# A change to a kernel

A Trainium2 kernel in raw Bass. Each change is traced through the code before it is run; then its result is given, and at the end why.

## The inputs

The reference program's inputs, by name, type and shape:

~~~text
x: float32 [4, 1024, 256]
ctx_1024: float32 [4, 77, 256]
L0_ffn_gate_w: float32 [16, 256]
L0_ffn_gate_b: float32 [16]
L0_ffn_We1: float32 [16, 256, 128]
L0_ffn_be1: float32 [16, 128]
L0_ffn_We2: float32 [16, 128, 256]
L0_ffn_be2: float32 [16, 256]
L0_ffn_We3: float32 [16, 256, 128]
L0_ffn_be3: float32 [16, 128]
L0_ffn_ws1: float32 [256, 256]
L0_ffn_bs1: float32 [256]
L0_ffn_ws2: float32 [256, 256]
L0_ffn_bs2: float32 [256]
L0_ffn_ws3: float32 [256, 256]
L0_ffn_bs3: float32 [256]
~~~

## The kernel

This version passes the check below. Parts that the changes do not touch are left out, as marked.

~~~python
import concourse.bass as bass
from concourse import mybir
ALU = mybir.AluOpType
ACT = mybir.ActivationFunctionType
AX = mybir.AxisListType
# ... lines 6 to 11 stand in the diff
CTX = 77
KC = D // P
CH = S // QUAD
# ... lines 15 to 17 left out
NT = (CTX + LANES - 1) // 2
# ... lines 19 to 21 left out
BACK = 64
PICK = 7
KR = BACK + NT
RUN = CH * (CTX + 1)
SEG = CH * (NT + LANES)
TILES = B * S // P
TOK = B * S
E = 16
G = 4
I = 128
MS = 2
# ... lines 33 to 39 stand in the diff
PW = 3 * B * XW // PICK
DUMP = 2 * TOK
# ... lines 42 to 45 left out
GT = 8
LAG = 2
# ... lines 48 to 50 left out
def build(nc, x, ctx, gate_w, gate_b, we1, be1, we2, be2, we3, be3, ws1, bs1, ws2, bs2, ws3, bs3, out):
# ... lines 52 to 54 left out
        return nc.alloc_psum_tensor(name, shape, dt)
    def sem(name):
# ... lines 57 to 67 stand in the diff
    def place(name, shape, dt=F32, at=None):
        cursor = top if at is None else at
        off = cursor[0]
        cursor[0] = off + size(shape, dt)
        assert cursor[0] <= nc.sbuf_usable_end, (name, cursor[0])
        return nc.alloc_sbuf_tensor_at(name, shape, dt, offset=off)
    ident = place("ident", [P, P])
# ... lines 75 to 77 left out
    sm = place("sm", [P, 10, CH])
# ... lines 79 to 87 left out
    xk = place("xk", [P, TILES, XW])
    w13_at = top[0]
    w13 = place("w13", [P, KC, E, WD])
    w2_at = top[0]
    w2 = place("w2", [P, E, WD])
    cost = place("cost", [P, CTX, CH], at=[w2_at])
    sw1 = place("sw1", [P, KC, MS * I])
    sw3 = place("sw3", [P, KC, MS * I])
    sw2 = place("sw2", [P, MS, D])
    sb1 = place("sb1", [P, MS])
# ... lines 98 to 104 stand in the diff
    ids = place("ids", [P, TILES])
    slot = place("slot", [P, 2, TILES], I32)
    wt = place("wt", [P, 2, TILES])
    etab = place("etab", [P, SLOT_TILES], I32)
    first_row = place("first_row", [P, E])
    lanes = place("lanes", [P, 8])
    landed = place("landed", [P, 8], I32)
    fill_row = place("fill_row", [P, E], I32)
    idx = place("idx", [P, 8], I32)
# ... lines 114 to 117 left out
    ctx_mean = place("ctx_mean", [CTX, B])
    low = top[0]
# ... lines 120 to 126 stand in the diff
    split_row = (split_at - r_at) // (4 * W)
    M = place("M", [P, NT, W])
    cst = place("cst", [P, NT, W])
    f_at = top[0]
    F = place("F", [P, NT, W])
    v_at = top[0]
    V = place("V", [P, NT + 1, W], BF16)
    A = place("A", [P, NT + 1, W], BF16)
    raw_at = top[0]
    raw = place("raw", [P, 2, NT, CH])
    xT = place("xT", [P, 2, KC, 4, P])
# ... lines 138 to 146 stand in the diff
    pick = place("pick", [CTX, KR], BF16, at=[pick_at])
    assert pick_at + size([CTX, KR], BF16) <= raw_at
    inv = place("inv", [P, CTX, CH], at=[f_at])
    rest = place("rest", [P, CTX, CH], at=[m_at])
    cursor = [low]
# ... lines 152 to 175 left out
    mask = place("mask", [P, 2, NT, CH], BF16, at=[r_at])
    maskU = place("maskU", [P, KR, CH], BF16, at=[raw_at])
    maskT = place("maskT", [KR, TILES, P], BF16, at=[m_at])
    cursor = [low]
# ... lines 180 to 183 left out
    gs, gk, gp = (place(n, [P, GT, G], at=cursor) for n in ("gs", "gk", "gp"))
# ... lines 185 to 211 stand in the diff
    silu_at = cursor[0]
    silu = place("silu", [P, 2, MS, 512], at=cursor)
    assert cursor[0] <= front_end, (cursor[0], front_end)
# ... lines 215 to 222 stand in the diff
    back = [place(f"back{g}", [P, 4, 2, D], at=cursor) for g in range(2)]
    assert cursor[0] <= prev_at
    back += [place("back2", [P, 4, 2, D], at=[low]), place("back3", [P, 4, 2, D], at=[r_at])]
    assert low + size([P, 4, 2, D], F32) <= r_at
    cursor = [w13_at]
    back += [place(f"back{g}", [P, 4, 2, D], at=cursor) for g in range(4, 8)]
    psT = [[ps(f"psT{h}{c}", [P, 4, P]) for c in range(KC)] for h in range(2)]
    psD = [ps(f"psD{h}", [P, 4, P]) for h in range(2)]
    psC = [ps(f"psC{i}", [P, 512]) for i in range(2)]
    psA = [psC[c][:, 0:B * CTX] for c in range(KC)]
    psM = psD[1][:, :, :].rearrange("p a b -> p (a b)")[:, 0:B * CTX]
    psS = psC[0][:, 384:384 + CTX]
    psG = psC[0][:, 464:464 + E]
    psW = psD[0][:, 0, 0:KC * E].rearrange("p (c e) -> p c e", c=KC)
    psQ = psC[1][0:CTX, 0:B * E].rearrange("i (b e) -> i b e", b=B)
    psL = psD[0][:, :, :].rearrange("p a b -> p (a b)").rearrange("p (t e) -> p t e", e=E)
# ... lines 239 to 245 stand in the diff
    def ys(u):
        return (ys_near, ys_far)[u % 8 // 4][:, u % 4, :]
    spare = psD[0][:, :, :].rearrange("p a b -> p (a b)")
# ... lines 249 to 258 left out
    def live(i, c):
        return not isinstance(i, int) or 0 <= 8 * i + c < SLOT_TILES
    def head(i, c):
        return isinstance(i, int) and 8 * i + c < 0
# ... lines 263 to 329 left out
    biases_loaded = sem("biases_loaded")
    expert_weights_loaded = sem("expert_weights_loaded")
    filled = sem("filled")
    fill_ready = sem("fill_ready")
# ... lines 334 to 347 left out
    ids_staged = sem("ids_staged")
# ... lines 349 to 364 left out
    x_gated = sem("x_gated")
# ... lines 366 to 378 stand in the diff
    silu_done = sem("silu_done")
# ... lines 380 to 385 left out
    etab_ready = sem("etab_ready")
    shared_small = sem("shared_small")
    tail_in = [sem(f"tail_in{i}") for i in range(8)]
# ... lines 389 to 394 stand in the diff
    passed = sem("passed")
# ... lines 396 to 400 left out
    def ends_out(b, lo, hi):
        at = PAD + b * (QUAD * RUN - PAD) + CH * lo
        dst = bass.AP(tensor=cost_skew.tensor, offset=at, ap=[[RUN, QUAD], [HALF + 2 * PAD * b, 2], [1, (hi - lo) * CH]])
# ... lines 404 to 427 left out
        return bass.AP(tensor=t, offset=lo * CH, ap=[[CTX * CH, P], [(CTX - hi - lo) * CH, 2], [1, (hi - lo) * CH]])
    with nc.Block() as block:
        @block.sync
        def _(sp):
            sp.dma_start(ctx_sb[:, :, :], ctx.rearrange("b i d -> i b d")).then_inc(ctx_loaded, 16)
            for g in range(4):
                sp.dma_start(xk[:, 8 * g:8 * g + 8, 0:D], x_rows[:, 8 * g:8 * g + 8, :]).then_inc(x_loaded[g], 16)
# ... lines 435 to 468 left out
            sp.dma_start(gb[:, :], gate_b.partition_broadcast(P)).then_inc(shared_small, 16)
# ... lines 470 to 476 stand in the diff
                sp.dma_start(mask_skew[:, :, lo:hi, :].rearrange("p s t k -> p s (t k)"),
                             mask[:, :, lo:hi, :].rearrange("p s t k -> p s (t k)")).then_inc(mask_out, 16)
                for rows in MASK_READS:
                    if rows[0] == lo:
                        sp.wait_ge(mask_out, 16 * (part + 1))
                        for h in range(2 if lo else 1):
                            for b in range(B):
                                sp.dma_start(*mask_rows(b, h, *rows)).then_inc(mask_in, 16)
            sp_row = [sp.alloc_register(f"sp_row{u}") for u in range(8)]
            sp.wait_ge(fill_rows_ready, 1)
# ... lines 487 to 502 stand in the diff
            sp.wait_ge(spare_filled, 16 * SPARE_TILES)
            sp.wait_ge(filled, 16 * E)
            sp.wait_ge(scattered[0], 32 * (GT - LAG) * (TILES // GT))
            sp.wait_ge(scattered[1], 32 * LAG * (TILES // GT))
            for u in range(8):
                load_slots(0, u)
            with sp.Fori(1, SLOT_TILES // 8) as i:
# ... lines 510 to 520 left out
            sp.wait_ge(h_ready, 2 * EARLY)
            for g in range(4):
                load_results(g)
            sp.wait_ge(y_done, SLOT_TILES)
            for g in range(4, 8):
                load_results(g)
            for g in range(7):
                sp.wait_ge(combined, g + 1)
                sp.dma_start(out_rows[:, 4 * g:4 * g + 4, :], xk[:, 4 * g:4 * g + 4, 0:D]).then_inc(out_done, 16)
            for j in range(2):
                sp.wait_ge(z_used, 2 * 7 + j + 1)
                sp.dma_start(out_rows[:, 28 + 2 * j:30 + 2 * j, :], xk[:, 28 + 2 * j:30 + 2 * j, 0:D]).then_inc(out_done, 16)
            for u in range(8):
                sp.wait_ge(res_out[u], 16 * len(range(u, SLOT_TILES, 8)))
            sp.wait_ge(out_done, 16 * 9)
        @block.gpsimd
        def _(pool):
            pool.memset(zeros[:, :], 0.0).then_inc(zeros_ready, 1)
            pool.memset(ident[:, :], 0.0).then_inc(pool_step, 1)
            pool.memset(ones[:, :], 1.0)
            pool.memset(eps[:, :], EPS)
            pool.memset(tiny[:, :], 1e-30).then_inc(fill_ready, 1)
            pool.memset(mean_w[:, :], 1.0 / D).then_inc(const_ready, 1)
            pool.wait_ge(pool_step, 1)
            pool.affine_select(out=ident[:, :], in_=ident[:, :], compare_op=ALU.not_equal, fill=1.0, base=0,
                               pattern=[[-1, P]], channel_multiplier=1).then_inc(const_ready, 1)
# ... lines 547 to 551 left out
            pool.affine_select(out=before[:, :], in_=before[:, :], compare_op=ALU.is_gt, fill=0.0, base=0,
                               pattern=[[1, P]], channel_multiplier=-1).then_inc(const_ready, 1)
            pool.affine_select(out=low_e[:, :, :], in_=low_e[:, :, :], compare_op=ALU.is_gt, fill=0.0, base=0,
                               pattern=[[1, G], [-1, G]], channel_multiplier=0).then_inc(const_ready, 1)
# ... lines 556 to 559 left out
            pool.iota(first_row[:, :], [[RG, E]], base=0, channel_multiplier=0,
                      allow_small_or_imprecise_dtypes=True).then_inc(const_ready, 1)
            for n, (lo, each) in enumerate(((0, TOK // (P // 2)), (P // 2, P // (P // 2)))):
                pool.wait_ge(const_ready, 7 + n)
                pool.iota(base_e[lo:lo + P // 2, :], [[each, E]], base=0, channel_multiplier=0,
                          allow_small_or_imprecise_dtypes=True).then_inc(const_ready, 1)
            pool.wait_ge(const_ready, 9)
            pool.iota(ids[:, :], [[2, TILES]], base=0, channel_multiplier=2 * TILES,
# ... lines 568 to 575 stand in the diff
            pool.tensor_copy(ctx_rest[:, :, :], ctx_sb[:, :, :])
            pool.tensor_copy(ctx_split[:, 0, :, 0:D], ctx_sb[:, :, :]).then_inc(split_step, 1)
# ... lines 578 to 588 left out
            for lo, hi, base, step in ((0, BACK, 0, -1), (BACK, KR, 1 - CTX, 1)):
                pool.affine_select(out=pick[:, lo:hi], in_=pick[:, lo:hi], compare_op=ALU.not_equal, fill=1.0, base=base,
                                   pattern=[[step, hi - lo]], channel_multiplier=1).then_inc(pick_ready, 1)
# ... lines 592 to 607 left out
            pool.iota(tile_no[:, :], [[1, SLOT_TILES]], base=0, channel_multiplier=0,
                      allow_small_or_imprecise_dtypes=True).then_inc(tables_ready, 1)
# ... lines 610 to 615 stand in the diff
            h_by = {9: 1, 28: 4, 42: 6, 47: 7, 48: 8, 54: 9, 56: 10, 62: 11}
            z_by = {19: 1, 34: 3, 35: 4, 50: 5, 51: 6, 58: 7, 60: 8}
# ... lines 618 to 624 stand in the diff
                        pool.wait_ge(gathered, gathered_by[k])
                    if k in turned_by:
# ... lines 627 to 629 left out
                    if k in h_by:
                        pool.wait_ge(h_ready, h_by[k])
# ... lines 632 to 639 stand in the diff
                    ins = pool.tensor_scalar(diag[:, w, u, :], ident[:, :], wt[:, w, TILES - 4 + u:TILES - 3 + u], None,
                                             ALU.mult)
            ins.then_inc(diag_ready, 1)
            def send(i, u):
                pool.wait_ge(y_read, 8 * i + u + 1)
                if not isinstance(i, int) or 8 * i + u + 4 <= SLOT_TILES:
                    pool.wait_ge(h_done, 8 * i + u + 4)
                pool.sem_inc(passed, 1)
                pool.indirect_dma_start(
                    out=results, out_offset=bass.IndirectOffsetOnAxis(ap=idx[:, u:u + 1], axis=0),
# ... lines 650 to 657 left out
        def _(act):
# ... lines 659 to 661 left out
            for c in range(KC):
                act.activation(ctxT[:, c, :, :].rearrange("p b i -> p (b i)"), psA[c], ACT.Copy,
                               scale=2.0).then_inc(ctxT_ready, 1)
# ... lines 665 to 674 left out
            def inverse_std(h):
                s = slice(CH // 2 * h, CH // 2 * (h + 1))
                act.wait_ge(var_ready, h + 1)
                act.activation(sm[:, 3, s], sm[:, 2, s], ACT.Ln).then_inc(log_ready, 1)
                act.wait_ge(log_ready, h + 1)
                act.activation(sm[:, 1, s], sm[:, 3, s], ACT.Exp, scale=-0.5).then_inc(std_ready, 1)
            def scaled(n):
                act.wait_ge(dist_ready, n + 1)
                act.wait_ge(norm_ready, n // 4 + 1)
                for k in range(4 * n, 4 * n + 4):
                    ins = act.activation(cost[:, :, k], psD[n % 2][:, k % 4, 0:CTX], ACT.Identity,
                                         scale=sm[:, 1, k:k + 1], bias=sm[:, 9, k:k + 1])
# ... lines 687 to 689 left out
            act.activation(gwT[:, :, :], psW, ACT.Copy).then_inc(gate_ready, 1)
            copy_turned(1)
            act.wait_ge(aa_spread, 1)
            act.activation(aa_row[:, :], psS, ACT.Copy).then_inc(row_ready, 1)
# ... lines 694 to 701 left out
            for part in range(len(PARTS)):
# ... lines 703 to 707 left out
                act.activation(r, c, ACT.Ln, bias=tiny[:, :]).then_inc(logged, 1)
                act.wait_ge(logged, part + 1)
                act.activation(r, r, ACT.Exp, scale=-0.5).then_inc(inverted, 1)
            def skewed(part):
                lo, hi = PARTS[part]
                act.wait_ge(cost_in[part], 32)
                act.activation(cst[:, lo:hi, 1:W].rearrange("p t (s k) -> p t s k", s=2),
                               raw[:, :, lo:hi, :].rearrange("p s t k -> p t s k"), ACT.Copy).then_inc(cst_ready, 1)
# ... lines 716 to 722 left out
            def mean_rows(lo, hi):
                for T in range(lo, hi):
                    if T >= 2:
                        act.wait_ge(x_mean_step, T - 1)
                    act.activation(psC[0][:, T % 2 * D:T % 2 * D + D], xk[:, T, 0:D], ACT.Copy, scale=-1.0 / D,
                                   accum_out=xk[:, T, XM:XW]).then_inc(x_mean_step, 1)
# ... lines 729 to 736 left out
            act.activation(ctx_sb[:, :, 0:E], psQ, ACT.Copy, scale=-0.5).then_inc(ctx_gate_read, 1)
# ... lines 738 to 742 left out
            for n in range(PICK):
                act.wait_ge(ctx_picked, n + 1)
                act.activation(ctx_parts[:, :, :, :].rearrange("r s b d -> r (s b d)")[:, PW * n:PW * n + PW],
                               psC[n % 2][0:KR, 0:PW], ACT.Copy).then_inc(picks_copied, 1)
# ... lines 747 to 751 left out
            act.activation(xk[:, :, D:XM], psL, ACT.Copy).then_inc(x_gate_ready, 1)
# ... lines 753 to 755 left out
            act.activation(minus[:, :], ident[:, :], ACT.Copy, scale=-1.0).then_inc(minus_ready, 1)
            act.activation(bs2_rows[0:1, :], bs2b[0:1, :], ACT.Copy)
            act.activation(bs2_part[:, 0, :], bs2b[:, :], ACT.Copy).then_inc(bs2_step, 1)
            act.wait_ge(bs2_left, 1)
            act.activation(bs2_rows[QUAD:QUAD + 1, :], psB[QUAD:QUAD + 1, :], ACT.Copy)
            act.activation(bs2_part[:, 1, :], psB, ACT.Copy).then_inc(bs2_step, 1)
            act.wait_ge(bs2_left, 2)
            act.activation(bs2_rows[2 * QUAD:2 * QUAD + 1, :], psB[2 * QUAD:2 * QUAD + 1, :],
                           ACT.Copy).then_inc(bs2_split, 1)
# ... lines 765 to 767 left out
            def mask_turns(g):
                act.wait_ge(mask_turned, g + 1)
                act.activation(maskT[:, GT * g + 4:GT * g + 8, :].rearrange("i t p -> i (t p)"),
# ... lines 771 to 777 stand in the diff
                act.activation(x2T[:, n // 2, :, lo:lo + 2 * P],
# ... lines 779 to 786 stand in the diff
            def shared_silu_half(g, m):
                act.wait_ge(h_ready, 2 * g + m + 1)
                if g >= 2:
                    act.wait_ge(z_ready, 2 * (g if g == 6 else g - 1))
                act.activation(silu[:, silu_half(g), m, :], psT[m][0][:, :, :].rearrange("p a b -> p (a b)"), ACT.Silu,
                               bias=sb1[:, m:m + 1]).then_inc(silu_ready, 1)
            def squares(*Ts):
                for T in Ts:
# ... lines 795 to 799 left out
                    act.activation(square[:, T % 2, :], xk[:, T, 0:D], ACT.Square, bias=xk[:, T, XM:XW],
                                   accum_out=sm[:, 2, T:T + 1]).then_inc(squared2, 1)
# ... lines 802 to 805 left out
            for g in range(TILES // GT):
# ... lines 807 to 809 left out
                act.activation(sm[:, 3, s], sm[:, 2, s], ACT.Ln, scale=1.0 / D, bias=eps[:, :]).then_inc(log2_ready, 1)
                act.wait_ge(log2_ready, g + 1)
                act.activation(sm[:, 1, s], sm[:, 3, s], ACT.Exp, scale=-0.5).then_inc(std2_ready, 1)
                squares(n, n + 1)
                exponentials(g)
                for pair in range(GT // 2):
# ... lines 816 to 824 stand in the diff
                else:
# ... lines 826 to 836 left out
            def act_step_of(i, c):
                q = 8 * i + c
                if live(i, c + 2):
# ... lines 840 to 842 left out
                    if not head(i, c - 2):
# ... lines 844 to 852 stand in the diff
                    if not head(i, c - 2):
                        act.wait_ge(gated, q - 1)
                    act.activation(sg[:, c % 2, :], psH[c % 4][:, 0:P], ACT.Silu,
                                   bias=w13f[:, bass.ds(e + D, 1)]).then_inc(silu_done, 1)
            act.wait_ge(etab_ready, 1)
            act.wait_ge(expert_weights_loaded, 112)
            pipeline(act, act_step_of)
            def scale_rows(g, *ws):
                act.wait_ge(tail_in[g], 16)
                for w in ws:
                    for T in range(4 * g, 4 * g + 4):
                        ins = act.activation(back[g][:, T % 4, w, :], back[g][:, T % 4, w, :], ACT.Copy,
                                             scale=wt[:, w, T:T + 1])
# ... lines 866 to 871 left out
            for u in range(4, 8):
                act.wait_ge(res_out[u], 16 * len(range(u, SLOT_TILES, 8)))
# ... lines 874 to 879 left out
        def _(pe):
            pe.wait_ge(const_ready, 2)
            pe.wait_ge(ctx_loaded, 16)
            for c in range(KC):
                for b in range(B):
                    mm = pe.transpose(psC[c][:, b * CTX:(b + 1) * CTX], ctx_sb[:, b, c * P:(c + 1) * P],
                                      ident[0:CTX, 0:CTX])
            mm.then_inc(ctx_turned, 1)
            pe.wait_ge(weights_loaded, 16)
            for c in range(KC):
                mm = pe.transpose(psW[:, c, :], gw[:, c * P:(c + 1) * P], ident[0:E, 0:E])
            mm.then_inc(gate_turned, 1)
            def centre():
                pe.wait_ge(ctxT_ready, KC)
                for c in range(KC):
                    mm = pe.matmul(psM, mean_w[:, :], ctxT[:, c, :, :].rearrange("p b i -> p (b i)"),
                                   start=(c == 0), stop=(c == KC - 1))
                mm.then_inc(mean_spread, 1)
                pe.wait_ge(squares_ready, KC)
                for b in range(B):
                    for c in range(KC):
                        mm = pe.matmul(psS[QUAD * b:QUAD * b + QUAD, :], ones[:, :], ctx_sq[:, c, b, :],
                                       start=(c == 0), stop=(c == KC - 1))
                mm.then_inc(aa_spread, 1)
# ... lines 904 to 907 left out
            def turn(n):
# ... lines 909 to 912 left out
                for c in range(KC):
                    for k in range(4):
                        mm = pe.transpose(psT[h][c][:, k, :], xk[:, 4 * n + k, c * P:(c + 1) * P], ident[:, :])
                mm.then_inc(turned, 1)
            def distances(n):
# ... lines 918 to 924 left out
                for k in range(4):
                    for b in range(B):
                        for c in range(KC):
                            mm = pe.matmul(psD[h][QUAD * b:QUAD * b + QUAD, k, 0:CTX],
                                           xT[:, h, c, k, QUAD * b:QUAD * b + QUAD], ctxT[:, c, b, :],
                                           start=(c == 0), stop=(c == KC - 1))
                mm.then_inc(dist_ready, 1)
# ... lines 932 to 939 left out
            for c in range(KC):
                mm = pe.matmul(psG, mean_w[:, :], gwT[:, c, :], start=(c == 0), stop=(c == KC - 1))
            mm.then_inc(gate_mean, 1)
            pe.wait_ge(gate_centred, 1)
            for b in range(B):
                for c in range(KC):
                    mm = pe.matmul(psQ[:, b, :], ctxT[:, c, b, :], gwT[:, c, :], start=(c == 0), stop=(c == KC - 1))
            mm.then_inc(ctx_gated, 1)
            def turn_nat(n):
                if n >= 2:
                    pe.wait_ge(nat_copied, n - 1)
                for c in range(KC):
                    for k in range(4):
                        mm = pe.transpose(psT[n % 2][c][:, k, :], xk[:, 4 * n + k, c * P:(c + 1) * P], ident[:, :])
                mm.then_inc(nat_turned, 1)
            def gate(n):
                pe.wait_ge(nat_copied, n + 1)
                for k in range(4):
                    for c in range(KC):
                        mm = pe.matmul(psL[:, 4 * n + k, :], xT[:, n % 2, c, k, :], gwT[:, c, :],
                                       start=(c == 0), stop=(c == KC - 1))
                mm.then_inc(x_gated, 1)
# ... lines 962 to 995 left out
            def turn_mask(T):
                dst = turned_bank(T // GT, T % GT // 4)[:, T % 4 * P:(T % 4 + 1) * P]
                pe.transpose(dst[0:BACK, :], maskU[:, 0:BACK, T], identb[:, :])
                mm = pe.transpose(dst[BACK:KR, :], maskU[:, BACK:KR, CH - 1 - T], identb[:, :])
                if T % GT == GT - 1:
                    mm.then_inc(mask_turned, 1)
            for T in range(2 * GT):
                turn_mask(T)
            def gather(T):
# ... lines 1005 to 1014 left out
                for part in range(3):
                    for b in range(B):
                        mm = pe.matmul(bank[QUAD * b:QUAD * b + QUAD, :], maskT[:, T, QUAD * b:QUAD * b + QUAD],
# ... lines 1018 to 1029 stand in the diff
                out_ = psR[:, GT * g:GT * g + GT, :]
                pe.matmul(out_, before[:, :], ohb[:, GT * g:GT * g + GT, :], start=True, stop=False)
                pe.matmul(out_, onesb[:, :], base_e[:, :].unsqueeze(1).to_broadcast([P, GT, E]), start=False, stop=False)
                if g:
                    pe.matmul(out_, onesb[:, :], prevb[:, g, :].unsqueeze(1).to_broadcast([P, GT, E]),
                              start=False, stop=False)
                for t in range(GT - 1):
                    later = GT - 1 - t
                    mm = pe.matmul(psR[:, GT * g + t + 1:GT * g + GT, :], onesb[:, :],
                                   ohb[:, GT * g + t, :].unsqueeze(1).to_broadcast([P, later, E]),
                                   start=False, stop=(t == GT - 2))
                mm.then_inc(ranked, 1)
            def shared_h_part(g, m, w):
# ... lines 1043 to 1051 left out
                for c in range(KC):
                    mm = pe.matmul(psT[m][w][:, :, :].rearrange("p a b -> p (a b)"),
                                   (sw1, sw3)[w][:, c, m * P:(m + 1) * P], x2T[:, g, c, :],
                                   start=(c == 0), stop=(c == KC - 1))
                if w:
                    mm.then_inc(h_ready, 1)
# ... lines 1058 to 1060 left out
            def shared_z_tile(g, j, u):
# ... lines 1062 to 1071 left out
                for m in range(MS):
                    mm = pe.matmul(z, silu[:, silu_half(g), m, (2 * j + u) * P:(2 * j + u + 1) * P], sw2[:, m, :],
                                   start=False, stop=(g < 7 and m == MS - 1))
                if g == 7:
# ... lines 1076 to 1078 left out
                    for w in range(2):
                        mm = pe.matmul(z, diag[:, w, 2 * j + u, :], back[7][:, 2 * j + u, w, :],
                                       start=False, stop=(w == 1))
                if u:
                    mm.then_inc(z_ready, 1)
# ... lines 1084 to 1131 left out
            pe.matmul(psN, onesb[:, :], prevb[:, TILES // GT, :], start=True, stop=True).then_inc(counted, 1)
            pe.wait_ge(x2T_ready, TILES // 2)
            warm_up(4, psD[0])
            for g in range(TILES // GT - 1, EARLY + AHEAD):
                shared_h(g, 0)
                shared_h(g, 1)
                shared_z(g - 1)
# ... lines 1139 to 1154 stand in the diff
                        pe.wait_ge(gated, q - 3)
# ... lines 1156 to 1162 stand in the diff
                if live(i, c - 2):
                    e = expert(pe, pe_expert, c - 2)
                    pe.wait_ge(gated, q - 1)
                    if not head(i, c - 4):
                        pe.wait_ge(y_read, q - 3)
                    pe.matmul(psY[c % 2], hgT[:, (c - 2) % 4, :], w2f[:, bass.ds(e, D)],
                              start=True, stop=True).then_inc(y_done, 1)
            pe.wait_ge(etab_ready, 1)
# ... lines 1171 to 1175 left out
            pe.wait_ge(y_read, SLOT_TILES)
# ... lines 1177 to 1182 left out
        def _(dve):
# ... lines 1184 to 1193 left out
            def variance(s, ready):
# ... lines 1195 to 1200 left out
                dve.tensor_scalar(sm[:, 2, s], sm[:, 6, s], 1.0 / D, EPS, ALU.mult, ALU.add).then_inc(ready, 1)
# ... lines 1202 to 1214 left out
            def norms(h):
# ... lines 1216 to 1220 left out
                dve.tensor_tensor(sm[:, 9, s], sm[:, 6, s], t, ALU.mult).then_inc(norm_ready, 1)
# ... lines 1222 to 1229 left out
            dve.tensor_copy(identb[:, :], ident[:, :]).then_inc(parts_ready, 1)
# ... lines 1231 to 1404 left out
            def take(*Ts):
                for T in Ts:
# ... lines 1407 to 1409 left out
                    dve.tensor_tensor(xk[:, T, :], gather_bank(T), xk[:, T, :], ALU.add).then_inc(x2_ready, 1)
# ... lines 1411 to 1419 left out
            def shared_add(g):
                for j in range(2):
                    n = 2 * g + j
                    dve.wait_ge(z_ready, n + 1)
                    pair = xk[:, 2 * n:2 * n + 2, 0:D]
# ... lines 1425 to 1488 left out
            def place_rows(g):
# ... lines 1490 to 1492 left out
                link(dve.tensor_tensor(prod_s[:, :, :, :], psR[:, s, :].unsqueeze(1).to_broadcast(two), oh[:, :, s, :],
                                       ALU.mult))
# ... lines 1495 to 1501 stand in the diff
            dve.wait_ge(x_gate_ready, 1)
# ... lines 1503 to 1506 left out
            for g in range(TILES // GT):
# ... lines 1508 to 1516 left out
                dve.tensor_tensor(sm[:, 4, s], xk[:, s, XM], sm[:, 1, s], ALU.mult).then_inc(norm2_ready, 1)
# ... lines 1518 to 1548 left out
            dve.tensor_scalar(jump[:, :], te[:, :], -float(P), float(RG), ALU.mult, ALU.add)
            link(dve.tensor_tensor_scan(tend[:, :], one_e[:, :], te[:, :], 0.0, ALU.mult, ALU.add))
# ... lines 1551 to 1556 stand in the diff
            shared_act_half(TILES // GT - 1, 0)
            link(dve.tensor_reduce(tmp[:, 0:SLOT_TILES], passed_e[:, :, :], AX.X, ALU.add))
            shared_act_half(TILES // GT - 1, 1)
            dve.tensor_scalar(etab[:, :], tmp[:, 0:SLOT_TILES], float(E - 1), float(WD), ALU.min, ALU.mult)
# ... lines 1561 to 1567 stand in the diff
            for g in range(TILES // GT, EARLY + AHEAD):
                shared_act_half(g, 0)
# ... lines 1570 to 1572 left out
            def dve_step_of(i, c):
                q = 8 * i + c
                if live(i, c - 3):
# ... lines 1576 to 1580 left out
                    dve.tensor_tensor(ys(r), psY[r % 2], b2f[:, bass.ds(e, D)],
                                      ALU.add).then_inc(y_read, 1)
                if live(i, c + 2):
# ... lines 1584 to 1586 left out
                    if not head(i, c - 2):
                        dve.wait_ge(h_done, q - 1)
# ... lines 1589 to 1599 stand in the diff
                        dve.wait_ge(y_done, q - 3)
                    dve.scalar_tensor_tensor(out=hgT[:, c % 4, :], in0=psH[c % 4][:, P:2 * P],
                                             scalar=w13f[:, bass.ds(e + D + 1, 1)], in1=sg[:, c % 2, :],
                                             op0=ALU.add, op1=ALU.mult).then_inc(gated, 1)
            dve.wait_ge(biases_loaded, 16)
            dve.wait_ge(expert_weights_loaded, 112)
            pipeline(dve, dve_step_of)
            whole = (1, 2, 3, 4)
            parts_of = (0, 2, 4, 6, 8, 9, 10)
            def combine(g, w):
                rows = xk[:, 4 * g:4 * g + 4, 0:D]
                if g in whole or (g and w):
                    dve.wait_ge(scaled_rows, parts_of[g] - 1 + w)
                    ins = dve.tensor_tensor(rows, back[g][:, :, w, :], rows, ALU.add)
# ... lines 1614 to 1623 left out
            def shared_add_half(g, j):
                n = 2 * g + j
                dve.wait_ge(z_ready, n + 1)
                pair = xk[:, 2 * n:2 * n + 2, 0:D]
# ... lines 1628 to 1670 left out
~~~

## The check

Each version is built for the chip and then run in the instruction-level simulator with its race detector on. The run must end, and the outputs must be finite and agree with the reference within bounds. A version can fail by a data race, a semaphore race, a deadlock, NaN or inf, wrong values, a read of memory that it has not written, or a refusal by the build. The simulator fills memory that was never written with NaN and refuses most reads of bytes that still belong to an earlier tile. The race detector takes semaphore waits and drains, with what follows from them, as order. Queue order serves between TensorE's matmuls and transposes, except in the row-tile case below; on another engine it does not order a compute instruction's write after an earlier compute instruction's read, whatever the distance. It also counts as data races, when nothing orders them, two engines on one PSUM bank and 32-partition quadrant, reads included; two matmuls from different row tiles of one tiling mode into one bank and quadrant; and two Pool instructions in which different Q7 cores both read or both write the same 16 partitions, the cores being counted from each operand's start partition. A wait on an engine's compute instruction covers its earlier compute instructions. Most reads of SBUF or PSUM bytes last written under another tensor's name are refused, padding included.

## Change 1, to the kernel above

~~~diff
--- before.py
+++ after.py
@@ -6,6 +6,7 @@
 F32 = mybir.dt.float32
 BF16 = mybir.dt.bfloat16
 I32 = mybir.dt.int32
+U16 = mybir.dt.uint16
 P = 128
 QUAD = 32
 B, S, D = 4, 1024, 256
@@ -33,7 +34,8 @@
 SLOT_TILES = (2 * TOK + E * (P - 1)) // P
 SPARE_TILES = 16
 RG = TOK + P
-ROW = D + 2
+HALF_ROW = D + 16
+ROW = HALF_ROW
 WD = D + 2
 XW = D + E + 1
 XM = D + E
@@ -57,11 +59,12 @@
         return nc.alloc_semaphore(name)
     cost_skew = nc.dram_tensor("cost_skew", (2 * P * RUN + 4 * LANES * CH,), F32, kind="Internal").ap()
     mask_skew = nc.dram_tensor("mask_skew", (P, 2, NT + LANES, CH), BF16, kind="Internal").ap()
-    slot_rows = nc.dram_tensor("slot_rows", (E * RG + SPARE_TILES * P, ROW), F32, kind="Internal").ap()
+    slot_rows = nc.dram_tensor("slot_rows", (2 * (E * RG + SPARE_TILES * P), HALF_ROW), U16, kind="Internal").ap()
     results = nc.dram_tensor("results", (DUMP, D), F32, kind="Internal").ap()
+    slot_pairs = slot_rows.rearrange("(s h) q -> s (h q)", h=2)
     top = [(nc.sbuf_base + 63) // 64 * 64]
     def size(shape, dt):
-        n = 2 if dt is BF16 else 4
+        n = 2 if dt in (BF16, U16) else 4
         for k in shape[1:]:
             n *= k
         return (n + 31) // 32 * 32
@@ -98,7 +101,7 @@
     sb3 = place("sb3", [P, MS])
     gwT = place("gwT", [P, KC, E])
     gb = place("gb", [P, E])
-    fill = place("fill", [P, ROW])
+    fill = place("fill", [P, 2 * HALF_ROW], U16)
     before = place("before", [P, P], BF16)
     onesb = place("onesb", [P, P], BF16)
     base_e = place("base_e", [P, E], BF16)
@@ -120,7 +123,7 @@
     ends = place("ends", [P, 2, NT, CH])
     r_at = top[0]
     R = place("R", [P, NT + 1, W])
-    top[0] = r_at + 13504
+    top[0] = r_at + 12224
     m_at = top[0]
     split_at = m_at - size([CTX, 3, B, XW], BF16)
     ctx_split = place("ctx_split", [CTX, 3, B, XW], BF16, at=[split_at])
@@ -138,9 +141,9 @@
     ctx_sb = place("ctx_sb", [CTX, B, D])
     ctx_rest = place("ctx_rest", [CTX, B, D])
     ctxT = place("ctxT", [P, KC, B, CTX])
-    top[0] = max(top[0], m_at + 82336)
+    aa_row = place("aa_row", [P, CTX])
+    top[0] = max(top[0], m_at + 83968)
     front_end = top[0]
-    aa_row = place("aa_row", [P, CTX])
     ctx_parts = place("ctx_parts", [KR, 3, B, XW], BF16)
     root = place("root", [P, CTX, CH], at=[v_at])
     pick_at = v_at + size([P, CTX, CH], F32)
@@ -185,27 +188,30 @@
     r1, r2 = (place(n, [P, GT], at=cursor) for n in ("r1", "r2"))
     slotf = place("slotf", [P, 2, GT], at=cursor)
     te, tend, one_e, jump = (place(n, [P, E], at=cursor) for n in ("te", "tend", "one_e", "jump"))
+    tile_no = place("tile_no", [P, SLOT_TILES], at=cursor)
+    tile_row = place("tile_row", [P, SLOT_TILES], at=cursor)
+    rowtab = place("rowtab", [P, SLOT_TILES], I32, at=cursor)
+    rowf = place("rowf", [P, SLOT_TILES], at=cursor)
+    prevb = place("prevb", [P, TILES // GT + 1, E], BF16, at=cursor)
     assert cursor[0] <= r_at
     jumps = place("jumps", [P, SLOT_TILES, E], at=[low])
     cursor = [r_at]
     prod_s, prod_w = (place(n, [P, 2, GT, E], at=cursor) for n in ("prod_s", "prod_w"))
+    norm_at = cursor[0]
     passed_e = place("passed_e", [P, SLOT_TILES, E], at=cursor)
+    norm = place("norm", [P, 4, D], at=[norm_at])
     tmp = place("tmp", [P, 512], at=cursor)
     square = tmp[:, :].rearrange("p (two d) -> p two d", two=2)
-    tile_no = place("tile_no", [P, SLOT_TILES], at=cursor)
-    tile_row = place("tile_row", [P, SLOT_TILES], at=cursor)
     sg = place("sg", [P, 2, P], at=cursor)
     hgT = place("hgT", [P, 4, P], at=cursor)
-    rowtab = place("rowtab", [P, SLOT_TILES], I32, at=cursor)
-    rowf = place("rowf", [P, SLOT_TILES], at=cursor)
     assert cursor[0] <= m_at
     w_now = place("w_now", [P, 4, KC, 2 * I], at=[m_at])
     assert size([P, 4, KC, 2 * I], F32) <= size([KR, TILES, P], BF16)
     cursor = [m_at + size([KR, TILES, P], BF16)]
     stage_at = cursor[0]
-    stage = place("stage", [P, TILES, ROW], at=cursor)
+    stage = place("stage", [P, TILES, 2, HALF_ROW], U16, at=cursor)
+    stage_ids = stage[:, :, 0, D:D + 4].bitcast(F32)
     prev_at = cursor[0]
-    prevb = place("prevb", [P, TILES // GT + 1, E], BF16, at=cursor)
     x2T_at = cursor[0]
     x2T = place("x2T", [P, TOK // 512, KC, 512], at=cursor)
     diag = place("diag", [P, 2, 4, P], at=[x2T_at + 4 * size([P, KC, 512], F32)])
@@ -215,8 +221,8 @@
     ys_far = place("ys_far", [P, 4, D], at=[silu_at])
     b2 = place("b2", [P, E, WD], at=[prev_at])
     cursor = [stage_at]
-    xs = place("xs", [P, 8, ROW], at=cursor)
-    xsT = place("xsT", [P, 4, KC, P], at=cursor)
+    xsT = place("xsT", [P, 8, KC, P], at=cursor)
+    slot_ids = place("slot_ids", [P, 8, 2], at=cursor)
     ys_near = place("ys_near", [P, 4, D], at=cursor)
     assert cursor[0] <= prev_at
     cursor = [cursor[0]]
@@ -239,7 +245,6 @@
     psR = psD[1][:, :, :].rearrange("p a b -> p (a b)").rearrange("p (t e) -> p t e", e=E)
     psN = psC[0][:, 0:E]
     psB = psC[1][:, 0:D]
-    psX = [psD[h][:, 0:2, :].rearrange("p a b -> p (a b)") for h in range(2)]
     psH = [psT[0][h][:, 0:2, :].rearrange("p a b -> p (a b)") for h in range(2)] + [psC[h][:, 0:2 * P] for h in range(2)]
     psY = [psT[1][h][:, 0:2, :].rearrange("p a b -> p (a b)") for h in range(2)]
     psZ = [[psT[1][j][:, :, :].rearrange("p a b -> p (a b)") for j in range(2)], [psC[j][:, :] for j in range(2)]]
@@ -366,13 +371,13 @@
     x_gate_ready = sem("x_gate_ready")
     spare_filled = sem("spare_filled")
     staged = sem("staged")
+    normed = sem("normed")
+    row_pads = sem("row_pads")
     h_ready = sem("h_ready")
     silu_ready = sem("silu_ready")
     act_ready = sem("act_ready")
     z_ready = sem("z_ready")
     z_used = sem("z_used")
-    x_turned = sem("x_turned")
-    xT_copied = sem("xT_copied")
     h_done = sem("h_done")
     w_act = sem("w_act")
     w_dve = sem("w_dve")
@@ -389,6 +394,7 @@
     scattered = [sem(f"scattered{late}") for late in range(2)]
     split_step = sem("split_step")
     xs_loaded = [sem(f"xs_loaded{i}") for i in range(8)]
+    ids_loaded = [sem(f"ids_loaded{i}") for i in range(8)]
     res_out = [sem(f"res_out{i}") for i in range(8)]
     zeros_ready = sem("zeros_ready")
     bs2_loaded = sem("bs2_loaded")
@@ -470,7 +476,7 @@
             sp.dma_start(bs2b[:, :], bs2.partition_broadcast(P)).then_inc(bs2_loaded, 16)
             sp.wait_ge(fill_ready, 3)
             for n in range(SPARE_TILES):
-                sp.dma_start(slot_rows[E * RG + n * P:E * RG + (n + 1) * P, :], fill[:, :]).then_inc(spare_filled, 16)
+                sp.dma_start(slot_pairs[E * RG + n * P:E * RG + (n + 1) * P, :], fill[:, :]).then_inc(spare_filled, 16)
             for part, lo in enumerate(MASK_CUTS):
                 hi = NT if part == 0 else MASK_CUTS[part - 1]
                 sp.wait_ge(mask_ready, part + 1)
@@ -487,16 +493,19 @@
             for e in range(E):
                 sp.reg_load(sp_row[e % 4], fill_row[0:1, e:e + 1])
                 at = sp.snap(sp_row[e % 4], min_val=e * RG, max_val=e * RG + TOK)
-                sp.dma_start(slot_rows[bass.ds(at, P), :], fill[:, :]).then_inc(filled, 16)
+                sp.dma_start(slot_pairs[bass.ds(at, P), :], fill[:, :]).then_inc(filled, 16)
             sp.wait_ge(h_ready, 2 * 4)
             sp.dma_start(b2[:, :, 0:D], be2.partition_broadcast(P)).then_inc(biases_loaded, 16)
             def load_slots(i, u):
                 if u % 4 == 0:
                     load_four(sp, sp_row, rowtab, i, u)
-                at = sp.snap(sp_row[u % 8], min_val=0, max_val=E * RG + (SPARE_TILES - 1) * P)
-                sp.dma_start(xs[:, u, :], slot_rows[bass.ds(at, P), :]).then_inc(xs_loaded[u], 16)
+                at = sp.snap(sp_row[u % 8], min_val=0, max_val=2 * (E * RG + (SPARE_TILES - 1) * P))
+                rows = slot_rows[bass.ds(at, 2 * P), :]
+                sp.dma_start_transpose(xsT[:, u, :, :].bitcast(U16), rows[:, 0:D]).then_inc(xs_loaded[u], 16)
+                sp.dma_start(slot_ids[:, u, :].bitcast(U16), rows.rearrange("(s h) q -> s h q", h=2)[:, 0, D:D + 4]
+                             ).then_inc(ids_loaded[u], 16)
             def load_later(i, u):
-                sp.wait_ge(x_turned, 8 * i + u - 7)
+                sp.wait_ge(h_done, 8 * i + u - 7)
                 sp.wait_ge(id_copied, 8 * i + u - 7)
                 load_slots(i, u)
             sp.wait_ge(etab_ready, 1)
@@ -568,8 +577,9 @@
                       allow_small_or_imprecise_dtypes=True).then_inc(const_ready, 1)
             pool.iota(ramp[:, :], [[1, QUAD]], base=0, channel_multiplier=0,
                       allow_small_or_imprecise_dtypes=True).then_inc(ramp_ready, 1)
-            pool.memset(fill[:, 0:D], 0.0).then_inc(fill_ready, 1)
-            pool.iota(fill[:, D:ROW], [[1, 2]], base=DUMP, channel_multiplier=1,
+            pool.memset(fill[:, :].bitcast(F32), 0.0).then_inc(fill_ready, 1)
+            pool.wait_ge(fill_ready, 2)
+            pool.iota(fill[:, D:D + 4].bitcast(F32), [[1, 2]], base=DUMP, channel_multiplier=1,
                       allow_small_or_imprecise_dtypes=True).then_inc(fill_ready, 1)
             pool.memset(pick[:, :], 0.0).then_inc(pick_ready, 1)
             pool.wait_ge(ctx_loaded, 16)
@@ -610,6 +620,9 @@
             pool.wait_ge(tables_ready, 1)
             pool.iota(tile_row[:, :], [[P, SLOT_TILES]], base=0, channel_multiplier=1,
                       allow_small_or_imprecise_dtypes=True).then_inc(tables_ready, 1)
+            pool.memset(stage[:, :, 0, D + 4:HALF_ROW], 0).then_inc(row_pads, 1)
+            pool.memset(stage[:, :, 1, D:HALF_ROW], 0).then_inc(row_pads, 1)
+            pool.wait_ge(row_pads, 2)
             gathered_by = {1: 15, 2: 17, 3: 18, 5: 20, 14: 23, 16: 25, 17: 26, 21: 28, 30: 30, 31: 31, 32: 32}
             turned_by = {6: 5, 8: 6, 10: 7, 12: 8, 22: 9, 23: 10, 25: 11, 27: 12, 36: 13, 38: 14, 39: 15, 41: 16}
             ranked_by = {13: 2, 29: 3, 43: 4}
@@ -618,7 +631,7 @@
             for T in range(TILES):
                 if T % GT == 0:
                     pool.wait_ge(routed, T // GT + 1)
-                    pool.wait_ge(staged, T + GT)
+                    pool.wait_ge(staged, (T + GT) // 2)
                 for w in range(2):
                     k = 2 * T + w
                     if k in gathered_by:
@@ -632,8 +645,8 @@
                     if k in z_by:
                         pool.wait_ge(z_ready, z_by[k])
                     pool.indirect_dma_start(
-                        out=slot_rows, out_offset=bass.IndirectOffsetOnAxis(ap=slot[:, w, T:T + 1], axis=0),
-                        in_=stage[:, T, :], in_offset=None).then_inc(scattered[T % GT // (GT - LAG)], 16)
+                        out=slot_pairs, out_offset=bass.IndirectOffsetOnAxis(ap=slot[:, w, T:T + 1], axis=0),
+                        in_=stage[:, T, :, :].rearrange("p h q -> p (h q)"), in_offset=None).then_inc(scattered[T % GT // (GT - LAG)], 16)
             pool.wait_ge(etab_ready, 1)
             for w in range(2):
                 for u in range(4):
@@ -771,7 +784,7 @@
                                turned_bank(g, 1), ACT.Copy).then_inc(maskT_act, 1)
             mask_turns(0)
             act.wait_ge(const_ready, CONSTS)
-            act.activation(stage[:, :, D:D + 1], ids[:, :].unsqueeze(2), ACT.Copy).then_inc(ids_staged, 1)
+            act.activation(stage_ids[:, :, 0:1], ids[:, :].unsqueeze(2), ACT.Copy).then_inc(ids_staged, 1)
             def turned2(n):
                 act.wait_ge(x2_turned, n + 1)
                 lo = n % 2 * 2 * P
@@ -779,8 +792,16 @@
                                psD[0][:, :, :].rearrange("p (c u) t -> p c (u t)", c=KC),
                                ACT.Copy).then_inc(x2T_ready, 1)
             def stage_tile(T):
-                act.activation(stage[:, T, 0:D], xk[:, T, 0:D], ACT.Identity, scale=sm[:, 1, T:T + 1],
-                               bias=sm[:, 4, T:T + 1]).then_inc(staged, 1)
+                if T % 2 == 0 and T >= 4:
+                    act.wait_ge(staged, T // 2 - 1)
+                act.activation(norm[:, T % 4, :], xk[:, T, 0:D], ACT.Identity, scale=sm[:, 1, T:T + 1],
+                               bias=sm[:, 4, T:T + 1]).then_inc(normed, 1)
+            def stage_halves(n):
+                act.wait_ge(normed, 2 * n + 2)
+                at = n % 2 * 2
+                act.activation(stage[:, 2 * n:2 * n + 2, :, 0:D],
+                               norm[:, at:at + 2, :].bitcast(U16).rearrange("p t (d h) -> p t h d", h=2),
+                               ACT.Copy).then_inc(staged, 1)
             def exponentials(g):
                 act.wait_ge(shifted, g + 1)
                 act.activation(orig[:, GT * g:GT * g + GT, :], t1[:, :, :], ACT.Exp).then_inc(expd, 1)
@@ -816,9 +837,11 @@
                     stage_tile(GT * g + 2 * pair)
                     if pair:
                         turned2(GT // 2 * g + pair - 1)
+                        stage_halves(GT // 2 * g + pair - 1)
                     stage_tile(GT * g + 2 * pair + 1)
                     if pair == 1:
                         squares(n + 2)
+                stage_halves(GT // 2 * g + GT // 2 - 1)
                 turned2(GT // 2 * g + GT // 2 - 1)
                 if g == 0:
                     mask_turns(2)
@@ -844,9 +867,6 @@
                         act.wait_ge(h_done, q - 1)
                     act.activation(w_now[:, (c + 2) % 4, 1, :], w13f[:, bass.ds(E * WD + e, 2 * I)],
                                    ACT.Copy).then_inc(w_act, 1)
-                    act.wait_ge(x_turned, q + 3)
-                    act.activation(xsT[:, (c + 2) % 4, :, :].rearrange("p c t -> p (c t)"),
-                                   psX[c % 2], ACT.Copy).then_inc(xT_copied, 1)
                 if live(i, c):
                     e = expert(act, act_expert, c)
                     act.wait_ge(h_done, q + 1)
@@ -1018,12 +1038,12 @@
                                        ctx_parts[:, part, b, :], start=(part == 0), stop=(part == 2))
                 mm.then_inc(gathered, 1)
             def turn2(n):
-                pe.wait_ge(staged, 2 * n + 2)
+                pe.wait_ge(normed, 2 * n + 2)
                 if n:
                     pe.wait_ge(x2T_ready, n)
                 for u in range(2):
                     for c in range(KC):
-                        mm = pe.transpose(psD[0][:, 2 * c + u, :], stage[:, 2 * n + u, c * P:(c + 1) * P], ident[:, :])
+                        mm = pe.transpose(psD[0][:, 2 * c + u, :], norm[:, (2 * n + u) % 4, c * P:(c + 1) * P], ident[:, :])
                 mm.then_inc(x2_turned, 1)
             def ranks(g):
                 pe.wait_ge(oh_ready, g + 1)
@@ -1139,16 +1159,8 @@
             pe_expert = [pe.alloc_register(f"pe_expert{u}") for u in range(8)]
             def pe_step_of(i, c):
                 q = 8 * i + c
-                if live(i, c + 2):
-                    r = c + 2
-                    pe.wait_ge(xs_loaded[r % 8], 16 * (i + r // 8 + 1))
-                    if not head(i, c):
-                        pe.wait_ge(xT_copied, q + 1)
-                    for k in range(KC):
-                        mm = pe.transpose(psX[r % 2][:, k * P:(k + 1) * P], xs[:, r % 8, k * P:(k + 1) * P], ident[:, :])
-                    mm.then_inc(x_turned, 1)
                 if live(i, c):
-                    pe.wait_ge(xT_copied, q + 1)
+                    pe.wait_ge(xs_loaded[c % 8], 16 * (i + c // 8 + 1))
                     pe.wait_ge(w_act, q + 1)
                     pe.wait_ge(w_dve, q + 1)
                     if not head(i, c - 4):
@@ -1156,7 +1168,7 @@
                     for lo in (0, I):
                         for k in range(KC):
                             mm = pe.matmul(psH[c % 4][:, lo:lo + P], w_now[:, c % 4, k, lo:lo + I],
-                                           xsT[:, c % 4, k, :], start=(k == 0), stop=(k == KC - 1))
+                                           xsT[:, c % 8, k, :], start=(k == 0), stop=(k == KC - 1))
                     mm.then_inc(h_done, 1)
                 if live(i, c + 1) and (c + 1) % 4 == 0:
                     load_four(pe, pe_expert, etab, i, c + 1)
@@ -1495,7 +1507,7 @@
                 link(dve.tensor_reduce(slotf[:, :, :], prod_s[:, :, :, :], AX.X, ALU.add))
                 if g == 0:
                     dve.wait_ge(ids_staged, 1)
-                dve.tensor_copy(stage[:, s, D + 1:ROW], slotf[:, 0, :].unsqueeze(2))
+                dve.tensor_copy(stage_ids[:, s, 1:2], slotf[:, 0, :].unsqueeze(2))
                 dve.tensor_copy(slot[:, :, s], slotf[:, :, :]).then_inc(routed, 1)
             dve.wait_ge(shared_small, 96)
             dve.wait_ge(const_ready, CONSTS)
@@ -1551,6 +1563,7 @@
             link(weigh(TILES // GT - 1))
             sq = [P, SLOT_TILES, E]
             dve.wait_ge(tables_ready, 2)
+            dve.wait_ge(staged, TILES // 2)
             link(dve.tensor_tensor(passed_e[:, :, :], tend[:, :].unsqueeze(1).to_broadcast(sq),
                                    tile_no[:, :].unsqueeze(2).to_broadcast(sq), ALU.is_le))
             start(dve.tensor_tensor(jumps[:, :, :], passed_e[:, :, :], jump[:, :].unsqueeze(1).to_broadcast(sq), ALU.mult))
@@ -1561,7 +1574,7 @@
             shared_add(TILES // GT - 2)
             link(dve.tensor_reduce(rowf[:, :], jumps[:, :, :], AX.X, ALU.add))
             link(dve.tensor_tensor(rowf[:, :], rowf[:, :], tile_row[:, :], ALU.add))
-            dve.tensor_copy(rowtab[:, :], rowf[:, :]).then_inc(etab_ready, 1)
+            dve.tensor_scalar(rowtab[:, :], rowf[:, :], 2.0, None, ALU.mult).then_inc(etab_ready, 1)
             link(dve.tensor_scalar(te[:, 0:8], lanes[:, :], tend[:, E - 1:E], -3.5, ALU.add, ALU.add))
             link(dve.tensor_scalar(te[:, 0:8], te[:, 0:8], 0.125, ROUND, ALU.mult, ALU.add))
             dve.tensor_scalar(landed[:, :], te[:, 0:8], -ROUND, 16.0, ALU.add, ALU.mult).then_inc(landed_ready, 1)
@@ -1589,11 +1602,11 @@
                     dve.tensor_copy(w_now[:, (c + 2) % 4, 0, :], w13f[:, bass.ds(e, 2 * I)]).then_inc(w_dve, 1)
                 if live(i, c):
                     e = expert(dve, dve_expert, c)
-                    dve.wait_ge(xs_loaded[c % 8], 16 * (i + c // 8 + 1))
+                    dve.wait_ge(ids_loaded[c % 8], 16 * (i + c // 8 + 1))
                     if not head(i, c - 8):
                         dve.wait_ge(res_out[c % 8], 16 * (i + c // 8))
-                    dve.scalar_tensor_tensor(out=idx[:, c % 8:c % 8 + 1], in0=xs[:, c % 8, D + 1:ROW],
-                                             scalar=rowf[:, bass.ds(q, 1)], in1=xs[:, c % 8, D:D + 1],
+                    dve.scalar_tensor_tensor(out=idx[:, c % 8:c % 8 + 1], in0=slot_ids[:, c % 8, 1:2],
+                                             scalar=rowf[:, bass.ds(q, 1)], in1=slot_ids[:, c % 8, 0:1],
                                              op0=ALU.not_equal, op1=ALU.add).then_inc(id_copied, 1)
                     dve.wait_ge(silu_done, q + 1)
                     if not head(i, c - 4):
~~~

### Trace

1. The hunks in order.
 - U16 is added; `size` counts it as 2 bytes.
 - ROW becomes HALF_ROW = 272 u16. `slot_rows` becomes u16 half rows, with the view `slot_pairs`.
 - `fill` becomes [P, 544] u16.
 - The R reserve becomes 12224 and the m_at reserve 83968; `aa_row` moves ahead of it.
 - `tile_no`, `tile_row`, `rowtab`, `rowf` and `prevb` move to the low cursor; `norm` aliases `passed_e`.
 - `stage` becomes u16 [P,32,2,272]; `prevb` leaves the space between `stage` and `x2T`.
 - `xs` goes, `xsT` gets 8 slots, and `slot_ids` and `ids_loaded` are new. psX, x_turned and xT_copied are removed.
 - SP loads by `dma_start_transpose` plus an id copy. Pool zeroes the pads and scatters pairs.
 - ACT writes `norm`, then u16 halves. PE turns `norm` and reads `xsT[:, c % 8]`. DVE doubles `rowtab` and reads `slot_ids`.

2. Sizes at r_at. TILES=32, KC=2, E=16, SLOT_TILES=(8192+2032)//128=79. prod_s and prod_w take 2048, `passed_e` 5056, `tmp` 2048, `sg` 1024, `hgT` 2048: 12224, which equals the new reserve. `norm` takes 4096 inside `passed_e`'s 5056. The top grows by −1280+1632−320+320 in the front and 32 for `fill`, tens of bytes in all.

3. Do `jumps` (at low, 79·16·4 = 5056 bytes) hit the moved tables? `jumps` is written while `jump` is read, and `tend` is read after it, so those already lie past low+5056 in the passing kernel. `tile_no` follows `jump` on the same cursor. Clear, and `assert cursor[0] <= r_at` guards the other end.

4. Layout of the transposed load. `rows[:, 0:D]` is 256 rows × 256 u16. Out is `xsT[:, u]` seen as [P, 2, 256] u16, with element (p, c, 2s+h) from row 2s+h, column c·128+p. Row 2s holds low halves and 2s+1 high halves (`"p t (d h) -> p t h d"`), so fp32 word s is rebuilt. Two-byte dtype, an SBUF destination and issue from SP meet the DMA transpose constraints on dtype, destination and engine in the Trainium skill. All transposes are on SP, so there is one stream.

5. Halves on ACT. Reading u16, computing in fp32 and writing u16 is exact below 65536. `norm` is a ring of 4. stage_tile(4) waits `staged` ≥ 1, i.e. halves 0, and ring reuse against PE: turned2(n) on ACT awaits x2_turned. Before stage_tile(4) (g=0, pair 2) ACT has run turned2(0) in pair 1, which covers PE's turn2(0) reading slots 0 and 1. stage_tile(6) follows turned2(1) in pair 2. Closed.

6. `passed_e` over `norm`: DVE has `dve.wait_ge(staged, TILES // 2)`, 16 in all; the last stage_halves gives 16. PE's last turn2(15) reads `norm` slots 2 and 3 too; DVE's order after it rests on left-out waits. Not decided here.

7. Load semaphores. Tile q reloads slot q%8 after `h_done` ≥ q−7, meaning tile q−8 has been multiplied, and `id_copied` ≥ q−7. PE waits xs_loaded[c%8] at 16(i+1): 16 for tile 0, 16·10 for the last, tile 78 (slot 6, i=9). Each slot has its own semaphore and only one load in flight. The row bound 2(E·RG+15·128)+256 equals the tensor's rows.

8. `fill`: memset raises fill_ready, Pool waits for 2, iota writes D:D+4 as F32 (offset 512 bytes, aligned) and makes 3, which SP awaits. `stage` pads: 0..D by halves, D:D+4 by ACT and DVE, the rest by memset with `row_pads` 2 before the scatter. Every byte of the row has a writer. Whether the pad memset can meet front-phase tensors depends on waits in left-out lines.

9. `prevb` moved: what did it hold up? Old order: `prev_at`, then `prevb` (5·16·2 = 160 bytes), then `x2T_at`. New order: `prev_at` equals `x2T_at`. Unchanged: `b2 = place("b2", [P, E, WD], at=[prev_at])`. Its size is 16·258·4 = 16512 bytes. An `x2T` group is KC·512·4 = 4096 bytes; groups 0 to 3 are 16384.
 Before: b2 ended at x2T_at + 16512 − 160 = x2T_at + 16352, inside group 3. Now it ends at x2T_at + 16512, which is 128 bytes inside group 4.

10. Does the DMA really write there, or only pad? `sp.dma_start(b2[:, :, 0:D], ...)`: row e=15 starts at 15·258·4 = 15480 and ends at 16504. So 120 bytes per partition, columns 226 to 255 of expert 15's bias, land on `x2T[:, 4, 0, 0:30]`.

11. Is that write ordered after the reads of group 4? SP waits `h_ready` ≥ 2·4 = 8. The increments go by group: silu awaits 2g+m+1, so 8 is group 3, m=1. PE reads group 4 in shared_h(4, ·) with `x2T[:, g, c, :]`, counts 9 and 10. In `for g in range(TILES // GT - 1, ...)`, shared_h(3,0), shared_h(3,1) and shared_z(2) come first, then shared_h(4, 0). No wait on `biases_loaded` in the printed PE lines precedes it, and such a wait would not help: the bytes would then be the bias. The ACT write of group 4 comes earlier (`pe.wait_ge(x2T_ready, TILES // 2)`), so the DMA can neither be redone nor be ordered before the data. PE's read and the DMA's write of the same bytes are unordered on every schedule.

12. The same tail meets `diag`, at x2T_at + 4·4096 = 16384: Pool writes diag[:, 0, 0, 0:30] over b2's expert 15, which DVE later reads through b2f. A second fault, met later.

13. Forecast. The 160-byte shift puts the b2 load on group 4 with a wait that covers groups 0 to 3 only. The unordered pair is certain and is met first. If the DMA lands before the read, the same bytes also read as another tensor's; the race is the likelier report. The other places close or rest on unseen lines.

Verdict before the run: it fails with a data race (chance of passing: 5 in 100).

### Result

The version failed with a data race.

~~~text
RaceCondition: Single-core race (core 0)
WRITE(b2_173) without proper synchronization with prior op READ(x2T_169) which is PE instruction #1172, but this WRITE is only synchronized with PE instructions through #1153. The current op is SDMA packets on HWDGE queue of SP (qSPDynamicHW) engines 0,1,2,3,4,5,6,7,8,9,10,11,12,13,14,15 (#86 on engine 0).
Prior Instruction I-3933 :  PE Matmult out=[dt.float32@psT11_set:[[512, 128], [1, 512]]] in=[dt.float32@x2T_169_set+4096:[[8192, 128], [1, 512]], dt.float32@sw3_68_set+128:[[512, 128], [1, 128]]] start_tensor_calc=True stop_tensor_calc=False tile_size=(128, 128) tile_position=(0, 0) 
Current Instruction I-406 :  SP DMACopy wait:S[h_ready]>=8 out=[dt.float32@b2_173_set:[[4128, 128], [258, 16], [1, 256]]] in=[dt.float32@in_L0_ffn_be2_set:[[0, 128], [256, 16], [1, 256]]] queue=qSPDynamicHW mode=Copy oob_is_err=True cce_op=AluOpType.bypass single_packet=False ant_dge_precooked=True  update:S[biases_loaded]+=16
~~~

## Trying a fix

Steps 9 to 12 found it: `WRITE(b2_173)` waits only for `h_ready` 8, while PE #1172 reads `x2T_169` from group 4. Moving `b2` 128 bytes down spares groups 4 and `diag` without more SBUF, but its load must then follow every scatter out of `stage`.

~~~diff
--- before.py
+++ after.py
@@ -220,5 +220,5 @@
     assert cursor[0] <= front_end, (cursor[0], front_end)
     ys_far = place("ys_far", [P, 4, D], at=[silu_at])
-    b2 = place("b2", [P, E, WD], at=[prev_at])
+    b2 = place("b2", [P, E, WD], at=[prev_at - 128])
     cursor = [stage_at]
     xsT = place("xsT", [P, 8, KC, P], at=cursor)
@@ -496,5 +496,4 @@
                 sp.dma_start(slot_pairs[bass.ds(at, P), :], fill[:, :]).then_inc(filled, 16)
             sp.wait_ge(h_ready, 2 * 4)
-            sp.dma_start(b2[:, :, 0:D], be2.partition_broadcast(P)).then_inc(biases_loaded, 16)
             def load_slots(i, u):
                 if u % 4 == 0:
@@ -514,4 +513,5 @@
             sp.wait_ge(scattered[0], 32 * (GT - LAG) * (TILES // GT))
             sp.wait_ge(scattered[1], 32 * LAG * (TILES // GT))
+            sp.dma_start(b2[:, :, 0:D], be2.partition_broadcast(P)).then_inc(biases_loaded, 16)
             for u in range(8):
                 load_slots(0, u)
~~~

`b2` now ends at x2T_at + 16384, where group 4 and `diag` begin; the kept `h_ready` wait covers groups 0 to 3, and both `scattered` waits cover the last 128 bytes of `stage`. DVE now gets `biases_loaded` later, so a deadlock is possible if a scatter needs DVE pipeline work; none is printed. The transposed load and the tables under `back2` were never reached, and they weigh most. Chance of passing: 66 in 100.

The patched version passed the check.

The run confirms that with `b2` at `[prev_at - 128]`, loaded after both `scattered` waits, the check passes; the patched version was not run on a chip. It cures the fault. It gives up loading the biases beside the scatters. Alternatively, restore a gap of 128 bytes before `x2T_at`, if SBUF for it is freed elsewhere. The printed sizes from `m_at` to the end of `silu` fill the reserve of 83968 bytes exactly, so that reserve may have to grow by 128 as well; this was not run. "must then follow every scatter" is too wide: those bytes lie in tile 31's row alone. "tables under `back2`" guesses at left-out lines.

## Why change 1 failed

The check's rule decides: a write by DMA and a read by PE of the same bytes need a wait that orders one after the other, and a wait covers only the instructions up to its count. Before the change the 160 bytes of `prevb` stood between `prev_at` and `x2T_at` and kept `b2` inside group 3.

A chip could be harmed: the matmul can read biases as activations, since the DMA waits only for group 3 and nothing printed holds it back until group 4 has been read.

The trace in hindsight. Steps 9 to 11 decided it, and their counts (16512, 160, 128, 120 bytes, `h_ready` 8) hold on recount.

Step 2 is false in its sum: "−1280+1632−320+320 in the front and 32 for `fill`, tens of bytes". The front terms as written give 352. With `aa_row` taken inside the reserve the front changes by −1280+1632−320 = 32, and `fill` adds 32, so 64.

Step 12's second fault, `diag` at x2T_at + 16384 over expert 15's bias, is in the printed addresses; no run shows it. In the patched version `b2` ends where `diag` begins.

Steps 6 and 8 left the reuse of `norm` by `passed_e` and the pad memset to left-out lines. The message does not touch them; the patched version keeps both and the simulator found no race there. Step 3 leaned on the passing kernel's layout.

To carry over. When a buffer is moved out of a packed region, recompute where every overlay placed at its old address now ends, and check that the wait before the overlay's write covers the last group it reaches.
